# A change to a kernel

A Trainium2 kernel in Tile for eight cores. Each change is traced through the code before it is run; then its result is given, and at the end why.

## The reference

~~~python
import numpy as np
import jax
import jax.numpy as jnp
def _softmax(x, axis=-1):
    return jax.nn.softmax(x, axis=axis)
def _gelu(x):
    return jax.nn.gelu(x, approximate=True)
def _silu(x):
    return jax.nn.silu(x)
def _sigmoid(x):
    return jax.nn.sigmoid(x)
def _layernorm(x, axis=-1, eps=1e-05):
    m = jnp.mean(x, axis=axis, keepdims=True)
    v = jnp.var(x, axis=axis, keepdims=True)
    return (x - m) / jnp.sqrt(v + eps)
def _scatter_add(tgt, idx, src, axis=0):
    return tgt.at[idx].add(src)
def _segment_sum(src, seg, n):
    return jax.ops.segment_sum(src, seg, n)
kernel_name = 'mk_xattn_ffn_d1_seqx_r2_7ed6f2'
def setup_float32(seed: int=0):
    np.random.seed(seed)
    _w = jnp.asarray
    def _rec_inputs():
        import jax
        import jax.numpy as jnp
        _rk = jax.random.key(0)
        x = -0.0002928 + 1 * jax.random.normal(jax.random.fold_in(_rk, 1), (16, 224, 512), jnp.float32)
        _lenS = 224 - jax.random.randint(jax.random.fold_in(_rk, 7), (16,), 0, max(1, 224 // 4) + 1, jnp.int32)
        _lenS2 = 750 - jax.random.randint(jax.random.fold_in(_rk, 8), (16,), 0, max(1, 750 // 4) + 1, jnp.int32)
        _ctx_1024P = jax.random.normal(jax.random.fold_in(_rk, 11), (16, 16, 512), jnp.float32)
        _ctx_1024c = jax.random.dirichlet(jax.random.fold_in(_rk, 511), 0.3 * jnp.ones((16,), jnp.float32), (16, 750))
        _ctx_1024t = jnp.einsum('bsk,bkd->bsd', _ctx_1024c, _ctx_1024P)
        _ctx_1024t = _ctx_1024t * jax.lax.rsqrt(jnp.mean(jnp.square(_ctx_1024t)) + 1e-12) * 0.953939
        ctx_1024 = -1.39393e-06 + 0.999914 * (_ctx_1024t + 0.3 * jax.random.normal(jax.random.fold_in(_rk, 611), (16, 750, 512), jnp.float32))
        return (x, ctx_1024)
    x, ctx_1024 = _rec_inputs()
    def _L0_xattn_setup():
        import jax, jax.numpy as jnp
        import numpy as np
        EMBED_DIM = 512
        NUM_HEADS = 16
        HEAD_DIM = EMBED_DIM // NUM_HEADS
        key = jax.random.key(0)
        ks = jax.random.split(key, 7)
        B, S, E = (2, 1024, EMBED_DIM)
        bound = float(np.sqrt(6.0 / (E + E)))
        mkw = lambda k: jax.random.uniform(k, (E, E), jnp.float32, -bound, bound)
        return {'query': jax.random.normal(ks[0], (B, S, E), jnp.float32), 'key': jax.random.normal(ks[1], (B, S, E), jnp.float32), 'value': jax.random.normal(ks[2], (B, S, E), jnp.float32), 'Wq': mkw(ks[3]), 'Wk': mkw(ks[4]), 'Wv': mkw(ks[5]), 'Wo': mkw(ks[6])}
    _L0_xattn_all = _L0_xattn_setup()
    _L0_xattn_in = {k: v for k, v in _L0_xattn_all.items() if k in ('Wq', 'Wk', 'Wv', 'Wo')}
    del _L0_xattn_all
    def _L0_ffn_setup():
        import jax, jax.numpy as jnp
        import numpy as np
        HIDDEN = 512
        FF = 2048
        N_EXPERTS = 8
        CAP_FACTOR = 1.0
        B, S = (4, 1024)
        STD = 0.02
        def _gelu(x):
            return x * 0.5 * (1.0 + jax.lax.erf(x / 1.41421))
        key = jax.random.key(0)
        ks = jax.random.split(key, 6)
        x = jax.random.normal(ks[0], (B, S, HIDDEN), dtype=jnp.float32)
        W_sw = jax.random.normal(ks[1], (HIDDEN, N_EXPERTS), dtype=jnp.float32) * STD
        b_sw = jnp.zeros((N_EXPERTS,), dtype=jnp.float32)
        W1 = jax.random.normal(ks[2], (N_EXPERTS, HIDDEN, FF), dtype=jnp.float32) * STD
        b1 = jnp.zeros((N_EXPERTS, FF), dtype=jnp.float32)
        W2 = jax.random.normal(ks[3], (N_EXPERTS, FF, HIDDEN), dtype=jnp.float32) * STD
        b2 = jnp.zeros((N_EXPERTS, HIDDEN), dtype=jnp.float32)
        return {'x': x, 'W_sw': W_sw, 'b_sw': b_sw, 'W1': W1, 'b1': b1, 'W2': W2, 'b2': b2}
    _L0_ffn_all = _L0_ffn_setup()
    _L0_ffn_in = {k: v for k, v in _L0_ffn_all.items() if k in ('W_sw', 'b_sw', 'W1', 'b1', 'W2', 'b2')}
    del _L0_ffn_all
    return {'x': x, 'ctx_1024': ctx_1024, 'L0_xattn_Wq': _L0_xattn_in['Wq'], 'L0_xattn_Wk': _L0_xattn_in['Wk'], 'L0_xattn_Wv': _L0_xattn_in['Wv'], 'L0_xattn_Wo': _L0_xattn_in['Wo'], 'L0_ffn_W_sw': _L0_ffn_in['W_sw'], 'L0_ffn_b_sw': _L0_ffn_in['b_sw'], 'L0_ffn_W1': _L0_ffn_in['W1'], 'L0_ffn_b1': _L0_ffn_in['b1'], 'L0_ffn_W2': _L0_ffn_in['W2'], 'L0_ffn_b2': _L0_ffn_in['b2']}
def reference_float32(x, ctx_1024, L0_xattn_Wq, L0_xattn_Wk, L0_xattn_Wv, L0_xattn_Wo, L0_ffn_W_sw, L0_ffn_b_sw, L0_ffn_W1, L0_ffn_b1, L0_ffn_W2, L0_ffn_b2):
    import jax
    import jax.numpy as jnp
    def _L0_xattn_ref(query, key, value, Wq, Wk, Wv, Wo):
        import jax, jax.numpy as jnp
        import numpy as np
        EMBED_DIM = 512
        NUM_HEADS = 16
        HEAD_DIM = EMBED_DIM // NUM_HEADS
        B, L, E = query.shape
        H, D = (NUM_HEADS, HEAD_DIM)
        scale = D ** (-0.5)
        q = (query @ Wq.T).reshape(B, L, H, D) * scale
        k = (key @ Wk.T).reshape(B, -1, H, D)
        v = (value @ Wv.T).reshape(B, -1, H, D)
        scores = jax.nn.sigmoid(jnp.einsum('blhd,bshd->bhls', q, k))
        o = jnp.einsum('bhls,bshd->blhd', scores, v).reshape(B, L, E)
        return o @ Wo.T
    def _L0_ffn_ref(x, W_sw, b_sw, W1, b1, W2, b2):
        import jax, jax.numpy as jnp
        import numpy as np
        HIDDEN = 512
        FF = 2048
        N_EXPERTS = 8
        CAP_FACTOR = 1.0
        B, S = (4, 1024)
        STD = 0.02
        def _gelu(x):
            return x * 0.5 * (1.0 + jax.lax.erf(x / 1.41421))
        Bb, Ss, D = x.shape
        T = Bb * Ss
        E = W1.shape[0]
        capacity = int(CAP_FACTOR * T / E)
        xf = x.reshape(T, D)
        logits = xf @ W_sw + b_sw
        probs = jax.nn.softmax(logits, axis=-1)
        pmax = jnp.max(probs, axis=-1)
        routes = jnp.argmax(probs, axis=-1)
        factor = pmax / jax.lax.stop_gradient(pmax)
        xs = xf * factor[:, None]
        onehot = jax.nn.one_hot(routes, E, dtype=jnp.int32)
        pos = jnp.cumsum(onehot, axis=0) - 1
        pos_tok = jnp.take_along_axis(pos, routes[:, None], axis=1)[:, 0]
        keep = pos_tok < capacity
        pos_safe = jnp.where(keep, pos_tok, capacity)
        buf = jnp.zeros((E, capacity + 1, D), dtype=xs.dtype)
        buf = buf.at[routes, pos_safe].set(xs)
        buf = buf[:, :capacity]
        h = _gelu(jnp.einsum('ecd,edf->ecf', buf, W1) + b1[:, None, :])
        expert_out = jnp.einsum('ecf,efd->ecd', h, W2) + b2[:, None, :]
        gathered = expert_out[routes, jnp.minimum(pos_tok, capacity - 1)]
        final = jnp.where(keep[:, None], gathered, xs)
        return final.reshape(Bb, Ss, D)
    x = x + _L0_xattn_ref(_layernorm(x, axis=-1), ctx_1024, ctx_1024, L0_xattn_Wq, L0_xattn_Wk, L0_xattn_Wv, L0_xattn_Wo)
    x = x + _L0_ffn_ref(_layernorm(x, axis=-1), L0_ffn_W_sw, L0_ffn_b_sw, L0_ffn_W1, L0_ffn_b1, L0_ffn_W2, L0_ffn_b2)
    return x
_drawn_inputs = setup_float32
def setup_float32(seed=0):
    import zlib
    import numpy as np
    out = dict(_drawn_inputs(seed))
    spreads = {'L0_ffn_b_sw': (0.0, 0.8), 'L0_ffn_b1': (0.0, 2.0), 'L0_ffn_b2': (0.0, 2.0)}
    factors = {'L0_ffn_W_sw': 8.0, 'L0_ffn_W1': 8.0, 'L0_ffn_W2': 8.0}
    for name, (base, spread) in spreads.items():
        noise = np.random.default_rng([zlib.crc32(name.encode()), seed]).standard_normal(out[name].shape)
        drawn = base * np.exp(spread * noise) if base else spread * noise
        out[name] = jnp.asarray(drawn.astype(out[name].dtype))
    for name, factor in factors.items():
        out[name] = (out[name] * factor).astype(out[name].dtype)
    return out
def setup_inputs():
    return {k: jnp.asarray(v).astype(jnp.bfloat16) for k, v in setup_float32(0).items()}
def reference(**inputs):
    out = reference_float32(**{k: v.astype(jnp.float32) for k, v in inputs.items()})
    return jax.tree.map(lambda v: v.astype(jnp.bfloat16), out)
~~~

## The kernel

This version passes the check below. Parts that the changes do not touch are left out, as marked.

~~~python
import concourse.bass as bass
from concourse import masks, mybir
BF = mybir.dt.bfloat16
F32 = mybir.dt.float32
I32 = mybir.dt.int32
U32 = mybir.dt.uint32
ACT = mybir.ActivationFunctionType
ALU = mybir.AluOpType
ENG = mybir.EngineType
R8 = ("core_a", "core_b", "hbm")
D = 512
NB = 2
L = 224
ST = 6
SK = 125
TT = 4
TP = 112
NT = 32
FF = 2048
E = 8
DW = D // 2
ROW = DW + 2
BIG = 8192.0
QN = (128, 128, 128, 64)
# ... lines 25 to 34 left out
def kernel(tc, ins, outs):
    nc = tc.nc
    out = outs[0].rearrange("b l d -> (b l) d")
    x = ins["x"].rearrange("b l d -> (b l) d")
    ctx = ins["ctx_1024"].rearrange("b s d -> (b s) d")
    wd = {n: ins["L0_xattn_W" + n] for n in "kqvo"}
    wsw = ins["L0_ffn_W_sw"]
    bsw = ins["L0_ffn_b_sw"]
    w1 = ins["L0_ffn_W1"].rearrange("e d f -> (e d) f")
# ... lines 44 to 96 stand in the diff
    nc.sync.dma_start(out=w2_sb[:], in_=w2.rearrange("(k p) d -> p k d", p=128))
    ident = cp.tile([128, 128], BF, name="ident")
    ones = cp.tile([128, 128], BF, name="ones")
    G.memset(ones[:], 1.0)
    G.affine_select(out=ident[:], in_=ones[:], pattern=[[1, 128]], compare_op=ALU.is_equal, fill=0.0, base=0, channel_multiplier=-1)
    mhalf = cp.tile([128, 1], F32, name="mhalf")
    G.memset(mhalf[:], -0.5)
    tri = cp.tile([128, 128], BF, name="tri")
    G.affine_select(out=tri[:], in_=ones[:], pattern=[[1, 128]], compare_op=ALU.is_ge, fill=0.0, base=0, channel_multiplier=-1)
    warm = cp.tile([1, 1], F32, name="warm")
    S.activation(out=warm[:], in_=mhalf[:1], func=ACT.Sigmoid)
    def late_consts():
        c = {}
# ... lines 110 to 128 stand in the diff
    kT = ep.tile([128, 4, NB, ST, SK], BF, name="kT")
    v_sb = ep.tile([SK, NB, ST, D], BF, name="v_sb")
    qT = cp.tile([128, 4, NB, L], BF, name="qT")
    oT = cp.tile([128, 4, NB, L], BF, name="oT")
    def copy_v(o, i):
        V.tensor_copy(out=o, in_=i)
    def copy_s(o, i):
        S.copy(out=o, in_=i)
    def copy_g(o, i):
        G.tensor_copy(out=o, in_=i)
    def small(shape, dt, name):
        return psm.tile(shape, dt, name=name, tag="small")
    def big(shape, dt, name):
        return pb.tile(shape, dt, name=name, tag="big")
    def transpose_w(n, m, alloc=small, cp_=copy_v):
        ps = alloc([128, 4, 128], BF, "ps_t")
        for i in range(4):
            P.transpose(ps[:, i], w_sb[n][:, m, i * 128:(i + 1) * 128], ident[:])
        cp_(wT[n][:, :, m * 128:(m + 1) * 128], ps[:])
# ... lines 148 to 154 stand in the diff
        V.bn_stats(out=st[:n], in_=src)
        mv = wp.tile([128, 2], F32, name="mv_" + nm, tag="mv", bufs=4)
        V.bn_aggr(out=mv[:n], in_=st[:n])
        ve = wp.tile([128, 1], F32, name="ve_" + nm, tag="ve", bufs=4)
        V.tensor_scalar(out=ve[:n], in0=mv[:n, 1:2], scalar1=1e-5, scalar2=None, op0=ALU.add)
        rs = wp.tile([128, 1], F32, name="rs_" + nm, tag="rs", bufs=4)
        G.tensor_tensor(out=rs[:n], in0=ve[:n], in1=mhalf[:n], op=ALU.pow)
        return mv, ve, rs
    def transpose_rows(dst, src, n, alloc=small, cp_=copy_v):
        ps = alloc([128, 4, 128], BF, "ps_r")
        for i in range(4):
            P.transpose(ps[:, i, :n], src[:, i * 128:(i + 1) * 128], ident[:n, :n])
        cp_(dst, ps[:, :, :n])
    xln = {}
    def x_stats(j):
        xln[j] = ln_stats(x_sb[:, j], TP, "x")
    def x_norm(j):
        mv, _, rs = xln.pop(j)
        xn = wp.tile([TP, D], BF, name="xn", bufs=2)
        V.tensor_scalar(out=xn[:], in0=x_sb[:, j], scalar1=mv[:TP, 0:1], scalar2=rs[:TP], op0=ALU.subtract, op1=ALU.mult)
        xln[j] = xn
    def x_t(j, alloc=small, cp_=copy_v):
        transpose_rows(xnT[:, :, j, :], xln.pop(j), TP, alloc, cp_)
    def proj_k(b, m, hf, alloc=small, cp_=copy_v):
        ps = alloc([128, 3 * SK], F32, "ps_k")
        for i in range(4):
            P.matmul(ps[:], lhsT=wT["k"][:, i, m * 128:(m + 1) * 128], rhs=ctxT[:, i, b, hf * 3:hf * 3 + 3, :], start=(i == 0), stop=(i == 3))
        cp_(kT[:, m, b, hf * 3:hf * 3 + 3, :], ps[:])
    def proj_v(b, t, alloc=small):
        ps = alloc([SK, D], F32, "ps_v")
        for i in range(4):
            P.matmul(ps[:], lhsT=ctxT[:, i, b, t, :], rhs=wT["v"][:, i, :], start=(i == 0), stop=(i == 3))
        copy_v(v_sb[:, b, t, :], ps[:])
    def proj_q(m, b, alloc=small, cp_=copy_v):
        ps = alloc([128, L], F32, "ps_q")
        for i in range(4):
            P.matmul(ps[:], lhsT=wT["q"][:, i, m * 128:(m + 1) * 128], rhs=xnT[:, i, 2 * b:2 * b + 2, :], start=(i == 0), stop=(i == 3))
        cp_(qT[:, m, b], ps[:])
    pts = {}
    def scores(g):
        b, m, tp = g // 12, (g % 12) // 3, g % 3
        scs = [big([SK, 2, 512], F32, "sc") for _ in range(2)]
        for t2 in range(2):
            for hh in range(4):
                P.matmul(
                    scs[hh // 2][:, hh % 2, t2 * L:(t2 + 1) * L],
                    lhsT=kT[hh * 32:(hh + 1) * 32, m, b, tp * 2 + t2, :],
                    rhs=qT[hh * 32:(hh + 1) * 32, m, b, :],
                    start=True, stop=True,
# ... lines 204 to 210 stand in the diff
    def av(g):
        b, m, tp = g // 12, (g % 12) // 3, g % 3
        if tp == 0:
            o_ps[0] = small([128, L], F32, "o_ps")
        for t2 in range(2):
            t = tp * 2 + t2
            for hh in range(4):
                P.matmul(
                    o_ps[0][hh * 32:(hh + 1) * 32, :],
                    lhsT=v_sb[:, b, t, m * 128 + hh * 32:m * 128 + (hh + 1) * 32],
                    rhs=pts[g][hh // 2][:, hh % 2, t2, :],
                    start=(t == 0), stop=(t == ST - 1),
                )
# ... lines 224 to 341 stand in the diff
            for t in range(6):
# ... lines 343 to 362 stand in the diff
        left = sum(w[0] for w in work)
        budget = left / max(1, n_slots - 1 - g)
        used = 0
        while work and (work[0][1] <= g or used < budget) and work[0][2] <= g:
            ns, due, first, f = work.pop(0)
            f()
# ... lines 369 to 445 stand in the diff
    copy_v(b1T[:], b1ps[:])
    hTs, x1g = {}, {}
    def ffn_in(q):
        n = QN[q]
        gT = lp.tile([128, 4, 128], BF, name="gT")
        transpose_rows(gT[:, :, :n], xg[q][:n, :DW].bitcast(BF), n)
        hT = lp.tile([128, 16, 128], BF, name="hT")
        for f in range(16):
            ps = big([128, 128], F32, "ps_h")
            for i in range(4):
                P.matmul(ps[:, :n], lhsT=w1_sb[:, i, f * 128:(f + 1) * 128], rhs=gT[:, i, :n], start=(i == 0), stop=(i == 3))
            S.activation(out=hT[:, f, :n], in_=ps[:, :n], func=ACT.Gelu, bias=b1T[:, f:f + 1])
        hTs[q] = hT
# ... lines 459 to 476 stand in the diff
                out=out, out_offset=bass.IndirectOffsetOnAxis(ap=idx_all[:, i, q:q + 1].bitcast(U32), axis=0),
                in_=rows_all[q][:, i, :], in_offset=None,
                bounds_check=E * TT * TP - 1, oob_is_err=False,
            )
            if scattered:
                tc.declare_no_dep(ins_.ins, group="scatter", reason="scattered rows are disjoint")
# ... lines 483 to 493 stand in the diff
    late_cm.__exit__(None, None, None)
~~~

## The check

Each version is built for the chip and then run in the instruction-level simulator with its race detector on. The run must end, and the outputs must be finite and agree with the reference within bounds. A version can fail by a data race, a semaphore race, a deadlock, NaN or inf, wrong values, a read of memory that it has not written, or a refusal by the build. The simulator fills memory that was never written with NaN and refuses most reads of bytes that still belong to an earlier tile. Tile gives a tile its slot at its first write; tiles of one tag take their slots in the order in which the code first writes them, while other ready work may be reordered; a deadlock over slots is found when the kernel is built.

## Change 1, to the kernel above

~~~diff
--- before.py
+++ after.py
@@ -44,53 +44,53 @@
     b1 = ins["L0_ffn_b1"].rearrange("e f -> (e f)")
     w2 = ins["L0_ffn_W2"].rearrange("e f d -> (e f) d")
     b2 = ins["L0_ffn_b2"]
-    xr = nc.dram_tensor("xr", [NB, E, 2, TP, ROW], I32)
+    xr = nc.dram_tensor("xr", [E, TT, TP, ROW], I32)
     with (
         tc.sbuf_pool(name="const", bufs=1) as cp,
         tc.sbuf_pool(name="work", bufs=3) as wp,
         tc.psum_pool(name="ps_big", bufs=3) as pb,
         tc.psum_pool(name="ps_small", bufs=2) as psm,
     ):
-        rmsg = cp.tile([TP, E, TT + 1], F32, name="rmsg")
+        rcnt = cp.tile([2 * E, E], BF, name="rcnt")
+        ridx = cp.tile([128, E, 4], F32, name="ridx")
         idx_all = cp.tile([128, 8, 4], I32, name="idx_all")
         rows_all = [cp.tile([128, QN[q] // 16, D], BF, name="rows_all%d" % q) for q in range(4)]
         with (
             tc.collective(
                 replica_groups=GROUPS,
-                shared_outs=[xr[:, :, :, :, :], rmsg[:], idx_all[:]] + [r[:] for r in rows_all],
-                sems=8,
+                shared_outs=[xr[:, :, :, :], rcnt[:], ridx[:], idx_all[:]] + [r[:] for r in rows_all],
+                sems=9,
             ) as cc,
             tc.manual_schedule(engines={ENG.PE, ENG.Activation, ENG.DVE, ENG.Pool}),
         ):
-            _body(tc, nc, cc, cp, wp, pb, psm, out, x, ctx, wd, wsw, bsw, w1, b1, w2, b2, xr, rmsg, idx_all, rows_all)
-def _body(tc, nc, cc, cp, wp, pb, psm, out, x, ctx, wd, wsw, bsw, w1, b1, w2, b2, xr, rmsg, idx_all, rows_all):
+            _body(tc, nc, cc, cp, wp, pb, psm, out, x, ctx, wd, wsw, bsw, w1, b1, w2, b2, xr, rcnt, ridx, idx_all, rows_all)
+def _body(tc, nc, cc, cp, wp, pb, psm, out, x, ctx, wd, wsw, bsw, w1, b1, w2, b2, xr, rcnt, ridx, idx_all, rows_all):
     V, S, P, G = nc.vector, nc.scalar, nc.tensor, nc.gpsimd
+    pid = nc.vector.partition_id()
     early_cm = tc.sbuf_pool(name="early", bufs=1)
     ep = early_cm.__enter__()
-    w_sb = {n: ep.tile([128, 4, D], BF, name="w_sb_" + n) for n in "kqvo"}
+    w_sb = {n: ep.tile([128, 4, D], BF, name="w_sb_" + n) for n in "kqv"}
     wv_ = {n: wd[n].rearrange("(m p) i -> p m i", p=128) for n in "kqvo"}
-    ctx_sb = ep.tile([SK, NB, ST, D], BF, name="ctx_sb")
+    ctx_sb = [ep.tile([SK, ST, D], BF, name="ctx_sb%d" % b, tag="ctx_sb") for b in range(1)]
     ctx_v = ctx.rearrange("(b p t) d -> p b t d", b=NB, t=ST)
     x_sb = cp.tile([TP, TT, D], BF, name="x_sb")
     x_v = x.rearrange("(j p) d -> p j d", p=TP)
     nc.sync.dma_start(out=w_sb["k"][:, 0], in_=wv_["k"][:, 0])
     nc.scalar.dma_start(out=x_sb[:, 0:2], in_=x_v[:, 0:2])
-    nc.sync.dma_start(out=ctx_sb[:, 0], in_=ctx_v[:, 0])
+    nc.sync.dma_start(out=ctx_sb[0][:], in_=ctx_v[:, 0])
     nc.scalar.dma_start(out=w_sb["q"][:, 0], in_=wv_["q"][:, 0])
     nc.sync.dma_start(out=w_sb["v"][:], in_=wv_["v"])
     nc.sync.dma_start(out=w_sb["k"][:, 1:], in_=wv_["k"][:, 1:])
     nc.sync.dma_start(out=w_sb["q"][:, 1:], in_=wv_["q"][:, 1:])
     nc.sync.dma_start(out=x_sb[:, 2:4], in_=x_v[:, 2:4])
-    nc.sync.dma_start(out=ctx_sb[:, 1], in_=ctx_v[:, 1])
-    nc.sync.dma_start(out=w_sb["o"][:], in_=wv_["o"])
     wsw_sb = cp.tile([128, 4, E], BF, name="wsw_sb")
     nc.sync.dma_start(out=wsw_sb[:], in_=wsw.rearrange("(k p) e -> p k e", p=128))
     bsw_sb = cp.tile([TP, E], BF, name="bsw_sb")
     nc.sync.dma_start(out=bsw_sb[:], in_=bsw[:].partition_broadcast(TP))
     b1_sb = cp.tile([16, 128], BF, name="b1_sb")
     nc.sync.dma_start(out=b1_sb[:], in_=b1.rearrange("(t p) -> t p", p=128))
-    b2_sb = cp.tile([1, D], BF, name="b2_sb")
-    nc.sync.dma_start(out=b2_sb[:], in_=b2[:, :])
+    b2_sb = cp.tile([128, D], BF, name="b2_sb")
+    nc.sync.dma_start(out=b2_sb[:], in_=b2[0, :].partition_broadcast(128))
     w1_sb = cp.tile([128, 4, FF], BF, name="w1_sb")
     nc.sync.dma_start(out=w1_sb[:], in_=w1.rearrange("(k p) f -> p k f", p=128))
     w2_sb = cp.tile([128, 16, D], BF, name="w2_sb")
@@ -110,19 +110,30 @@
         c["iota_e"] = cp.tile([TP, E], U32, name="iota_e")
         G.iota(c["iota_e"][:], pattern=[[1, E]], base=0, channel_multiplier=0)
         c["iota_p"] = cp.tile([TP, 128], BF, name="iota_p")
-        G.iota(c["iota_p"][:], pattern=[[1, 128]], base=0, channel_multiplier=0, allow_small_or_imprecise_dtypes=True)
+        G.iota(c["iota_p"][:], pattern=[[1, 128]], base=1, channel_multiplier=0, allow_small_or_imprecise_dtypes=True)
         c["thr"] = cp.tile([TP, 5], F32, name="thr")
-        G.iota(c["thr"][:], pattern=[[128, 5]], base=0, channel_multiplier=0, allow_small_or_imprecise_dtypes=True)
-        G.memset(c["thr"][:, 4:5], 448.0)
-        c["val"] = cp.tile([TP, NT, 3], F32, name="val")
-        G.iota(c["val"][:, :, 2].rearrange("p (c h j) -> p c h j", h=2, j=2), pattern=[[2 * TP, E], [2 * E * TP, NB], [TP, 2]], base=TP, channel_multiplier=0, allow_small_or_imprecise_dtypes=True)
-        G.iota(c["val"][:, :, 0], pattern=[[TP, NT]], base=TP, channel_multiplier=0, allow_small_or_imprecise_dtypes=True)
-        G.iota(c["val"][:, :, 1], pattern=[[0, NT]], base=0, channel_multiplier=1, allow_small_or_imprecise_dtypes=True)
-        c["onesf"] = cp.tile([TP, E], F32, name="onesf")
-        G.memset(c["onesf"][:], 1.0)
-        c["cum"] = cp.tile([TP, E + 1], F32, name="cum")
-        G.memset(c["cum"][:, 0:1], BIG - 1.0)
+        G.iota(c["thr"][:], pattern=[[128, 5]], base=1, channel_multiplier=0, allow_small_or_imprecise_dtypes=True)
+        G.memset(c["thr"][:, 4:5], 449.0)
+        c["row_p"] = cp.tile([TP, 1], F32, name="row_p")
+        G.iota(c["row_p"][:], pattern=[[0, 1]], base=0, channel_multiplier=1, allow_small_or_imprecise_dtypes=True)
+        tab = cp.tile([TP, NT], F32, name="tab")
+        G.iota(tab[:], pattern=[[TP, NT]], base=TP, channel_multiplier=0, allow_small_or_imprecise_dtypes=True)
+        c["row_t"] = cp.tile([TP, TT], F32, name="row_t")
+        V.tensor_copy(out=c["row_t"][:], in_=tab[:, bass.ds(pid * TT, TT)])
+        low = cp.tile([2 * E, E, TP], BF, name="low")
+        G.memset(low[:], 1.0)
+        G.affine_select(out=low[:], in_=low[:], pattern=[[2, E], [0, TP]], compare_op=ALU.is_ge, fill=0.0, base=-1, channel_multiplier=-1)
+        c["lower"] = cp.tile([2 * E, TP], BF, name="lower")
+        V.tensor_copy(out=c["lower"][:], in_=low[:].rearrange("p r m -> p (r m)")[:, bass.ds(pid * TP, TP)])
+        c["pick"] = cp.tile([TP, 2, 2], BF, name="pick")
+        G.memset(c["pick"][:], 0.0)
+        for h in range(2):
+            G.memset(c["pick"][:, h, h:h + 1], 1.0)
+        for q in range(4):
+            G.memset(xg[q][:], 0)
         return c
+    xg = [cp.tile([128, ROW], I32, name="xg%d" % q) for q in range(4)]
+    bt = cp.tile([TP, 2, E, ROW], I32, name="bt")
     wT = {n: cp.tile([128, 4, D], BF, name="wT_" + n) for n in "kqvo"}
     ctxT = ep.tile([128, 4, NB, ST, SK], BF, name="ctxT")
     xnT = cp.tile([128, 4, TT, TP], BF, name="xnT")
@@ -148,7 +159,7 @@
     def transpose_ctx(b, i, alloc=small, cp_=copy_v):
         ps = alloc([128, 6, 128], BF, "ps_t")
         for t in range(ST):
-            P.transpose(ps[:, t, :SK], ctx_sb[:, b, t, i * 128:(i + 1) * 128], ident[:SK, :SK])
+            P.transpose(ps[:, t, :SK], ctx_sb[b][:, t, i * 128:(i + 1) * 128], ident[:SK, :SK])
         cp_(ctxT[:, i, b], ps[:, :, :SK])
     def ln_stats(src, n, nm):
         st = wp.tile([128, 6], F32, name="st_" + nm, tag="st", bufs=4)
@@ -204,7 +215,7 @@
                 )
         pts[g] = []
         for hp in range(2):
-            pt = wp.tile([SK, 2, 2, L], BF, name="pt", bufs=14)
+            pt = wp.tile([SK, 2, 2, L], BF, name="pt", bufs=12)
             S.activation(out=pt[:].rearrange("p a b l -> p a (b l)"), in_=scs[hp][:, :, :2 * L], func=ACT.Sigmoid, scale=32.0 ** -0.5)
             pts[g].append(pt)
     o_ps = {}
@@ -224,118 +235,164 @@
         del pts[g]
         if tp == 2:
             copy_v(oT[:, m, b, :], o_ps[0][:])
-    x1f = cp.tile([TP, TT, D], F32, name="x1f")
+    x1f = cp.tile([TP, 2, D], F32, name="x1f")
     xrow = cp.tile([TP, TT, ROW], I32, name="xrow")
     onehot = cp.tile([TP, TT, E], BF, name="onehot")
     csum = cp.tile([TP, E], F32, name="csum")
-    fin = {}
     K = {}
     def router_consts():
         ps = small([TP, E], F32, "ps_c")
         for i in range(4):
             P.matmul(ps[:], lhsT=ones[:, :TP], rhs=wsw_sb[:, i, :], start=(i == 0), stop=(i == 3))
         copy_v(csum[:], ps[:])
-    def fin_a(j, alloc, copy_eng):
-        b, lh = j // 2, j % 2
-        ps = alloc([TP, D], F32, "ps_wo")
-        for m in range(4):
-            P.matmul(ps[:], lhsT=oT[:, m, b, lh * TP:(lh + 1) * TP], rhs=wT["o"][:, m, :], start=(m == 0), stop=(m == 3))
-        V.tensor_tensor(out=x1f[:, j], in0=ps[:], in1=x_sb[:, j], op=ALU.add)
-        x1b = wp.tile([TP, D], BF, name="x1b", bufs=2)
-        copy_eng(x1b[:], x1f[:, j])
-        fin[j] = (x1b, ln_stats(x1f[:, j], TP, "y"))
-    def fin_b(j, alloc, norm_on_act):
-        x1b, (mv, ve, rs) = fin[j]
-        x1T = wp.tile([128, 4, TP], BF, name="x1T", bufs=2)
-        transpose_rows(x1T[:], x1b, TP, alloc)
-        meta = xrow[:, j, DW:].bitcast(F32)
-        if norm_on_act:
-            nmr = wp.tile([TP, 1], F32, name="nmr", bufs=2)
-            V.scalar_tensor_tensor(out=nmr[:], in0=mv[:TP, 0:1], scalar=-1.0, in1=rs[:TP], op0=ALU.mult, op1=ALU.mult)
-            S.activation(out=xrow[:, j, :DW].bitcast(BF), in_=x1f[:, j], func=ACT.Identity, bias=nmr[:], scale=rs[:TP])
-            G.tensor_tensor(out=meta[:, 0:1], in0=ve[:TP], in1=rs[:TP], op=ALU.mult)
-            G.tensor_copy(out=meta[:, 1:2], in_=mv[:TP, 0:1])
-        else:
-            G.tensor_scalar(out=xrow[:, j, :DW].bitcast(BF), in0=x1f[:, j], scalar1=mv[:TP, 0:1], scalar2=rs[:TP], op0=ALU.subtract, op1=ALU.mult)
-            G.tensor_tensor(out=meta[:, 0:1], in0=ve[:TP], in1=rs[:TP], op=ALU.mult)
-            G.tensor_copy(out=meta[:, 1:2], in_=mv[:TP, 0:1])
-        fin[j] = (x1T, mv, rs)
-    def send_rows(j):
-        cc.remote_dma_broadcast_einops(xr[j // 2, :, j % 2], xrow[:, j], remote_sem=cc.sems[j // 2], repeat="R p d -> S R p d")
-    def fin_c(j, alloc):
-        x1T, mv, rs = fin.pop(j)
-        lps = alloc([TP, E], F32, "lps")
-        for i in range(4):
-            P.matmul(lps[:], lhsT=x1T[:, i, :], rhs=wsw_sb[:, i, :], start=(i == 0), stop=(i == 3))
-        lt = wp.tile([TP, E], F32, name="lt")
-        V.scalar_tensor_tensor(out=lt[:], in0=csum[:], scalar=mv[:TP, 0:1], in1=lps[:], op0=ALU.mult, op1=ALU.subtract)
-        lu = wp.tile([TP, E], F32, name="lu")
-        V.tensor_scalar(out=lu[:], in0=lt[:], scalar1=rs[:TP], scalar2=-1.0, op0=ALU.mult, op1=ALU.mult)
-        lg = wp.tile([TP, E], F32, name="lg")
-        V.tensor_tensor(out=lg[:], in0=lu[:], in1=bsw_sb[:], op=ALU.add)
-        mx = wp.tile([TP, 8], F32, name="mx")
-        V.max(out=mx[:], in_=lg[:])
-        ix = wp.tile([TP, 8], U32, name="ix")
-        V.max_index(out=ix[:], in_max=mx[:], in_values=lg[:])
-        V.tensor_tensor(out=onehot[:, j], in0=K["iota_e"][:], in1=ix[:, 0:1].to_broadcast([TP, E]), op=ALU.is_equal)
+    class Half:
+        def __init__(self, b):
+            self.b = b
+            self.x1b = [wp.tile([TP, D], BF, name="x1b", bufs=2) for _ in range(2)]
+            self.x1T = [wp.tile([128, 4, TP], BF, name="x1T", bufs=2) for _ in range(2)]
+            self.mv = cp.tile([TP, 2, 2], F32, name="mv%d" % b)
+            self.st = cp.tile([TP, 2, 6], F32, name="st%d" % b)
+            self.x1 = [None, None]
+        def wo(self, lh, ps, m0, m1):
+            for m in range(m0, m1):
+                P.matmul(ps, lhsT=oT[:, m, self.b, lh * TP:(lh + 1) * TP], rhs=wT["o"][:, m, :], start=(m == 0), stop=False)
+            if m1 == 4:
+                P.matmul(ps, lhsT=ident[:TP, :TP], rhs=x_sb[:, 2 * self.b + lh], start=False, stop=True)
+        def stats(self, lh, src):
+            V.bn_stats(out=self.st[:, lh], in_=src)
+        def scales(self):
+            b, mv = self.b, self.mv
+            for lh in range(2):
+                V.bn_aggr(out=mv[:, lh], in_=self.st[:, lh])
+            ve = cp.tile([TP, 2], F32, name="ve%d" % b)
+            V.tensor_scalar(out=ve[:], in0=mv[:, :, 1], scalar1=1e-5, scalar2=None, op0=ALU.add)
+            self.rs = cp.tile([TP, 2], F32, name="rs%d" % b)
+            G.tensor_tensor(out=self.rs[:], in0=ve[:], in1=mhalf[:TP, 0:1].to_broadcast([TP, 2]), op=ALU.pow)
+            meta = xrow[:, 2 * b:2 * b + 2, DW:].bitcast(F32)
+            V.tensor_copy(out=meta[:, :, 1], in_=mv[:, :, 0])
+            t0 = cp.tile([TP, 2, E], F32, name="t0%d" % b)
+            V.tensor_tensor(out=t0[:], in0=csum[:].unsqueeze(1).to_broadcast([TP, 2, E]), in1=mv[:, :, 0:1].to_broadcast([TP, 2, E]), op=ALU.mult)
+            V.tensor_tensor(out=meta[:, :, 0], in0=ve[:], in1=self.rs[:], op=ALU.mult)
+            t1 = cp.tile([TP, 2, E], F32, name="t1%d" % b)
+            V.tensor_tensor(out=t1[:], in0=bsw_sb[:].unsqueeze(1).to_broadcast([TP, 2, E]), in1=meta[:, :, 0:1].to_broadcast([TP, 2, E]), op=ALU.mult)
+            self.off = cp.tile([TP, 2, E], F32, name="off%d" % b)
+            V.tensor_tensor(out=self.off[:], in0=t0[:], in1=t1[:], op=ALU.subtract)
+            self.nmr = cp.tile([TP, 2], F32, name="nmr%d" % b)
+            V.scalar_tensor_tensor(out=self.nmr[:], in0=mv[:, :, 0], scalar=-1.0, in1=self.rs[:], op0=ALU.mult, op1=ALU.mult)
+        def norm(self, lh, src, on_act):
+            dst = xrow[:, 2 * self.b + lh, :DW].bitcast(BF)
+            if on_act:
+                S.activation(out=dst, in_=src, func=ACT.Identity, bias=self.nmr[:, lh:lh + 1], scale=self.rs[:, lh:lh + 1])
+            else:
+                G.tensor_scalar(out=dst, in0=src, scalar1=self.rs[:, lh:lh + 1], scalar2=self.nmr[:, lh:lh + 1], op0=ALU.mult, op1=ALU.add)
+        def transposes(self, lh, alloc, cp_):
+            transpose_rows(self.x1T[lh][:], self.x1b[lh], TP, alloc, cp_)
+        def logits(self):
+            lps = small([TP, 2, E], F32, "lps")
+            for lh in range(2):
+                for i in range(4):
+                    P.matmul(lps[:, lh], lhsT=self.x1T[lh][:, i, :], rhs=wsw_sb[:, i, :], start=(i == 0), stop=(i == 3))
+            lg = cp.tile([TP, 2, E], F32, name="lg%d" % self.b)
+            V.tensor_tensor(out=lg[:], in0=lps[:], in1=self.off[:], op=ALU.subtract)
+            mx = cp.tile([TP, 2, 8], F32, name="mx%d" % self.b)
+            ix = cp.tile([TP, 2, 8], U32, name="ix%d" % self.b)
+            for lh in range(2):
+                V.max(out=mx[:, lh], in_=lg[:, lh])
+            for lh in range(2):
+                V.max_index(out=ix[:, lh], in_max=mx[:, lh], in_values=lg[:, lh])
+            V.tensor_tensor(out=onehot[:, 2 * self.b:2 * self.b + 2], in0=K["iota_e"][:].unsqueeze(1).to_broadcast([TP, 2, E]), in1=ix[:, :, 0:1].to_broadcast([TP, 2, E]), op=ALU.is_equal)
+        def send(self, lh):
+            j = 2 * self.b + lh
+            cc.remote_dma_broadcast_einops(xr[:, j], xrow[:, j], remote_sem=cc.sems[self.b], repeat="R p d -> S R p d")
+    halves = [None, None]
+    def fin0_a(lh):
+        if lh == 0:
+            halves[0] = Half(0)
+        hf = halves[0]
+        ps = small([TP, D], F32, "ps_wo")
+        hf.wo(lh, ps[:], 0, 4)
+        copy_v(x1f[:, lh], ps[:])
+        copy_g(hf.x1b[lh][:], x1f[:, lh])
+        hf.stats(lh, x1f[:, lh])
+    def fin0_b():
+        hf = halves[0]
+        hf.scales()
+        for lh in range(2):
+            hf.norm(lh, x1f[:, lh], False)
+            hf.send(lh)
     def baseline_load(h):
-        bt = lp.tile([128, 14, ROW], I32, name="bt", bufs=1)
-        G.dma_start(out=bt[:], in_=xr[h].rearrange("c j p d -> (c j p) d").rearrange("(q n) d -> q n d", n=14))
-        return bt
-    def baseline_store(h, bt, on_act):
-        dst = out.rearrange("(c h r) d -> h c (r d)", c=8, h=2)[h]
-        yt = lp.tile([128, 14, D], BF, name="yt", bufs=1)
-        mt = bt[:, :, DW:].bitcast(F32)
-        sp1 = lp.tile([128, 14, 1], F32, name="sp1", bufs=1)
-        V.tensor_scalar(out=sp1[:], in0=mt[:, :, 0:1], scalar1=1.0, scalar2=None, op0=ALU.add)
-        for n in range(14):
+        for j in range(2):
+            nc.sync.dma_start(out=bt[:, j], in_=xr[:, 2 * h + j].rearrange("c p d -> p c d"))
+    def baseline(h, on_act):
+        dst = out.rearrange("(c h j p) d -> h j p c d", c=E, h=NB, j=2)[h]
+        sp1 = wp.tile([TP, 2, E, 1], F32, name="sp1", bufs=1)
+        mt = bt[:, :, :, DW:].bitcast(F32)
+        for j in range(2):
             if on_act:
-                S.activation(out=yt[:, n], in_=bt[:, n, :DW].bitcast(BF), func=ACT.Identity, scale=sp1[:, n], bias=mt[:, n, 1:2])
+                S.add(sp1[:, j], mt[:, j, :, 0:1], 1.0)
             else:
-                V.tensor_scalar(out=yt[:, n], in0=bt[:, n, :DW].bitcast(BF), scalar1=sp1[:, n], scalar2=mt[:, n, 1:2], op0=ALU.mult, op1=ALU.add)
-        for c in range(8):
-            nc.sync.dma_start(out=dst[c].rearrange("(u k) -> u k", u=16), in_=yt[16 * c:16 * c + 16].rearrange("u n d -> u (n d)"))
+                V.tensor_scalar(out=sp1[:, j], in0=mt[:, j, :, 0:1], scalar1=1.0, scalar2=None, op0=ALU.add)
+            for c in range(E):
+                y = bt[:, j, c, :DW].bitcast(BF)
+                if on_act:
+                    S.activation(out=y, in_=y, func=ACT.Identity, scale=sp1[:, j, c], bias=mt[:, j, c, 1:2])
+                else:
+                    V.tensor_scalar(out=y, in0=y, scalar1=sp1[:, j, c], scalar2=mt[:, j, c, 1:2], op0=ALU.mult, op1=ALU.add)
+                if c % 4 == 3:
+                    nc.sync.dma_start(out=dst[j, :, c - 3:c + 1], in_=bt[:, j, c - 3:c + 1, :DW].bitcast(BF))
     transpose_w("k", 0, big)
     x_stats(0)
     x_stats(1)
     x_norm(0)
     x_norm(1)
-    x_t(0, big, copy_s)
-    x_t(1, big, copy_s)
-    for i in range(4):
-        transpose_ctx(0, i, big, copy_s if i % 2 else copy_v)
+    transpose_ctx(0, 0, big, copy_s)
+    transpose_ctx(0, 1, big, copy_s)
+    x_t(0, big, copy_v)
+    x_t(1, big, copy_v)
+    transpose_ctx(0, 2, big, copy_s)
+    transpose_ctx(0, 3, big, copy_v)
     transpose_w("q", 0, big)
     proj_k(0, 0, 0, big, copy_s)
     proj_q(0, 0, big)
     proj_k(0, 0, 1, big, copy_s)
+    ctx_sb.append(ep.tile([SK, ST, D], BF, name="ctx_sb1", tag="ctx_sb"))
+    nc.sync.dma_start(out=ctx_sb[1][:], in_=ctx_v[:, 1])
     K.update(late_consts())
+    def load_wo():
+        w_sb["o"] = ep.tile([128, 4, D], BF, name="w_sb_o", tag="w_sb_v")
+        nc.sync.dma_start(out=w_sb["o"][:], in_=wv_["o"])
     work = []
     def add(ns, due, f, first=0):
         work.append((ns, due, first, f))
     for m in range(4):
         add(240, 99, lambda m=m: transpose_w("v", m))
+    add(0, 99, load_wo)
     for t in range(2):
         add(1050, 99, lambda t=t: proj_v(0, t))
     for m in range(1, 4):
-        add(240, 3 * m - 1, lambda m=m: transpose_w("k", m))
-        add(240, 3 * m - 1, lambda m=m: transpose_w("q", m))
-        add(770, 3 * m - 1, lambda m=m: proj_k(0, m, 0))
-        add(770, 3 * m - 1, lambda m=m: proj_k(0, m, 1))
-        add(460, 3 * m - 1, lambda m=m: proj_q(m, 0))
+        due = 3 * m - 2
+        add(240, due, lambda m=m: transpose_w("k", m))
+        add(240, due, lambda m=m: transpose_w("q", m))
+        add(770, due, lambda m=m: proj_k(0, m, 0))
+        add(460, due, lambda m=m: proj_q(m, 0))
+        add(770, due, lambda m=m: proj_k(0, m, 1))
         if m == 1:
             for t in range(2, 6):
-                add(1050, 99, lambda t=t: proj_v(0, t))
+                add(1050, 4, lambda t=t: proj_v(0, t))
+                if t in (3, 4):
+                    add(0, 99, lambda t=t: x_stats(t - 1))
         if m == 2:
-            add(0, 99, lambda: (x_stats(2), x_stats(3)))
-            add(0, 99, lambda: (x_norm(2), x_norm(3)))
+            add(0, 99, lambda: x_norm(2))
+            add(0, 99, lambda: x_norm(3))
+    for i in range(4):
+        add(360, 10, lambda i=i: transpose_ctx(1, i))
     for j in (2, 3):
-        add(240, 11, lambda j=j: x_t(j))
-    for i in range(4):
-        add(360, 11, lambda i=i: transpose_ctx(1, i))
+        add(240, 10, lambda j=j: x_t(j))
     for m in range(4):
-        for hf in range(2):
-            add(770, 11 + 3 * m, lambda m=m, hf=hf: proj_k(1, m, hf))
-        add(460, 11 + 3 * m, lambda m=m: proj_q(m, 1))
+        due = 10 + 3 * m
+        add(770, due, lambda m=m: proj_k(1, m, 0))
+        add(460, due, lambda m=m: proj_q(m, 1))
+        add(770, due, lambda m=m: proj_k(1, m, 1))
         if m == 0:
             for mm in range(4):
                 add(240, 99, lambda mm=mm: transpose_w("o", mm))
@@ -343,20 +400,19 @@
                 add(1050, 99, lambda t=t: proj_v(1, t))
             add(60, 99, router_consts)
         if m == 1:
-            for j in range(2):
-                add(1050, 99, lambda j=j: fin_a(j, small, copy_g), first=15)
+            for lh in range(2):
+                add(1300, 99, lambda lh=lh: fin0_a(lh), first=15)
         if m == 2:
-            for j in range(2):
-                add(240, 99, lambda j=j: (fin_b(j, small, False), send_rows(j)))
-        if m == 3:
-            for j in range(2):
-                add(100, 99, lambda j=j: fin_c(j, small))
+            add(0, 99, fin0_b)
+            for lh in range(2):
+                add(240, 99, lambda lh=lh: halves[0].transposes(lh, small, copy_v))
+            add(200, 99, lambda: halves[0].logits())
     n_slots = 24
     todo = []
     for g in range(n_slots):
         scores(g)
         todo.append(g)
-        if g >= 7:
+        if g >= 5:
             if len(todo) > 3:
                 for _ in range(3):
                     av(todo.pop(0))
@@ -369,77 +425,85 @@
             used += ns
     while work:
         work.pop(0)[3]()
+    cc.wait_inc(cc.sems[0], 32, acquire=[xr[:, 0:2]])
+    baseline_load(0)
+    h1 = halves[1] = Half(1)
+    wps = big([TP, 2, 512], F32, "wps")
+    while len(todo) > 3:
+        av(todo.pop(0))
+    for lh in range(2):
+        h1.wo(lh, wps[:, lh], 0, 3)
     for q in todo:
         av(q)
+    for lh in range(2):
+        h1.wo(lh, wps[:, lh], 3, 4)
     S.activation(out=warm[:], in_=mhalf[:1], func=ACT.Gelu)
     early_cm.__exit__(None, None, None)
     late_cm = tc.sbuf_pool(name="late", bufs=2, reuse_waits="tile")
     lp = late_cm.__enter__()
-    fin_a(2, big, copy_s)
-    fin_a(3, big, copy_s)
-    fin_b(2, big, True)
-    fin_b(3, big, True)
-    fin_c(2, small)
-    fin_c(3, small)
-    cc.wait_inc(cc.sems[0], 32, acquire=[xr[0]])
-    bl0 = baseline_load(0)
-    baseline_store(0, bl0, True)
-    cps = small([TP, TT + 1, E], F32, "cps")
-    for j in range(TT + 1):
-        last = min(j, TT - 1)
-        for jj in range(last + 1):
-            P.matmul(cps[:, j, :], lhsT=(tri if jj == j else ones)[:TP, :TP], rhs=onehot[:, jj, :], start=(jj == 0), stop=(jj == last))
-    msg = cp.tile([TP, E, TT + 1], F32, name="msg")
-    V.scalar_tensor_tensor(out=msg[:, :, :TT].rearrange("p e j -> p j e"), in0=cps[:, :TT, :], scalar=BIG, in1=onehot[:], op0=ALU.subtract, op1=ALU.mult)
-    copy_v(msg[:, :, TT], cps[:, TT, :])
-    cc.remote_dma_broadcast_einops(rmsg[:], msg[:], remote_sem=cc.sems[2], rearrange="R p S j -> S p R j")
-    send_rows(2)
-    send_rows(3)
-    cc.wait_inc(cc.sems[2], 16, acquire=[rmsg[:]])
-    cum = K["cum"]
-    V.tensor_tensor_scan(out=cum[:, 1:], data0=K["onesf"][:], data1=rmsg[:, :, TT], initial=BIG - 1.0, op0=ALU.mult, op1=ALU.add)
-    pos = cp.tile([TP, E, TT], F32, name="pos")
-    V.tensor_tensor(out=pos[:], in0=rmsg[:, :, :TT], in1=cum[:, :E].unsqueeze(2).to_broadcast([TP, E, TT]), op=ALU.add)
-    posf = pos[:].rearrange("p e j -> p (e j)")
-    ge = cp.tile([TP, NT, 5], F32, name="ge")
-    V.tensor_tensor(out=ge[:], in0=posf.unsqueeze(2).to_broadcast([TP, NT, 5]), in1=K["thr"][:].unsqueeze(1).to_broadcast([TP, NT, 5]), op=ALU.is_ge)
-    nq = cp.tile([TP, NT], F32, name="nq")
+    for lh in range(2):
+        copy_s(h1.x1b[lh][:], wps[:, lh])
+        h1.stats(lh, wps[:, lh])
+    for lh in range(2):
+        h1.transposes(lh, big, copy_v)
+    h1.scales()
+    h1.logits()
+    for lh in range(2):
+        h1.norm(lh, wps[:, lh], True)
+    cnt_ps = small([2, E], F32, "cnt_ps")
+    for j in range(TT):
+        P.matmul(cnt_ps[:], lhsT=K["pick"][:, j // 2, :], rhs=onehot[:, j, :], start=(j == 0), stop=(j == TT - 1))
+    cnt = cp.tile([2, E], BF, name="cnt")
+    copy_v(cnt[:], cnt_ps[:])
+    cc.remote_dma_broadcast_einops(rcnt[:], cnt[:], remote_sem=cc.sems[2], repeat="R h e -> S (R h) e")
+    h1.send(0)
+    h1.send(1)
+    cps = small([TP, TT, E], F32, "cps")
+    P.matmul(cps[:], lhsT=tri[:TP, :TP], rhs=onehot[:], start=True, stop=False)
+    for j in range(1, TT):
+        P.matmul(cps[:, j:, :], lhsT=ones[:TP, :TP], rhs=onehot[:, j - 1:j, :].to_broadcast([TP, TT - j, E]), start=False, stop=False)
+    cc.wait_inc(cc.sems[2], 16, acquire=[rcnt[:]])
+    P.matmul(cps[:], lhsT=K["lower"][:], rhs=rcnt[:].unsqueeze(1).to_broadcast([2 * E, TT, E]), start=False, stop=True)
+    u = cp.tile([TP, TT, E], F32, name="u")
+    V.tensor_tensor(out=u[:], in0=cps[:], in1=onehot[:], op=ALU.mult)
+    pos = cp.tile([TP, TT], F32, name="pos")
+    V.tensor_reduce(out=pos[:], in_=u[:], axis=mybir.AxisListType.X, op=ALU.add)
+    ge = cp.tile([TP, TT, 5], F32, name="ge")
+    V.tensor_tensor(out=ge[:], in0=pos[:].unsqueeze(2).to_broadcast([TP, TT, 5]), in1=K["thr"][:].unsqueeze(1).to_broadcast([TP, TT, 5]), op=ALU.is_ge)
+    nq = cp.tile([TP, TT], F32, name="nq")
     V.tensor_reduce(out=nq[:], in_=ge[:, :, 1:4], axis=mybir.AxisListType.X, op=ALU.add)
-    pr = cp.tile([TP, NT], F32, name="pr")
-    V.scalar_tensor_tensor(out=pr[:], in0=nq[:], scalar=-128.0, in1=posf, op0=ALU.mult, op1=ALU.add)
-    mk = cp.tile([TP, NT, 4], F32, name="mk")
+    mk = cp.tile([TP, TT, 4], BF, name="mk")
     V.tensor_tensor(out=mk[:], in0=ge[:, :, 0:4], in1=ge[:, :, 1:5], op=ALU.subtract)
-    rh = cp.tile([TP, NT, 3, 4], BF, name="rh")
-    for k in (2, 0, 1):
-        V.tensor_tensor(out=rh[:, :, k], in0=mk[:], in1=K["val"][:, :, k:k + 1].to_broadcast([TP, NT, 4]), op=ALU.mult)
-    ips = small([128, 3, 4], F32, "ips")
-    for t in range(NT):
-        oh = lp.tile([TP, 128], BF, name="oh", bufs=10)
-        eng = G if t % 3 == 2 else V
-        eng.tensor_scalar(out=oh[:], in0=K["iota_p"][:], scalar1=pr[:, t:t + 1], scalar2=None, op0=ALU.is_equal)
-        P.matmul(ips[:], lhsT=oh[:], rhs=rh[:, t], start=(t == 0), stop=(t == NT - 1))
-    ig = cp.tile([128, 4], F32, name="ig")
-    V.tensor_scalar(out=ig[:], in0=ips[:, 2], scalar1=-float(TP), scalar2=None, op0=ALU.add)
-    idg = cp.tile([128, 4], I32, name="idg")
-    V.tensor_tensor(out=idg[:], in0=ig[:], in1=ips[:, 1], op=ALU.add)
+    pr = cp.tile([TP, TT], F32, name="pr")
+    V.scalar_tensor_tensor(out=pr[:], in0=nq[:], scalar=-128.0, in1=pos[:], op0=ALU.mult, op1=ALU.add)
+    rh = cp.tile([TP, TT, E, 4], BF, name="rh")
+    G.tensor_tensor(out=rh[:], in0=onehot[:].unsqueeze(3).to_broadcast([TP, TT, E, 4]), in1=mk[:].unsqueeze(2).to_broadcast([TP, TT, E, 4]), op=ALU.mult)
+    ips = small([128, E, 4], F32, "ips")
+    for j in range(TT):
+        for k in range(2):
+            oh = lp.tile([TP, 128], BF, name="oh", bufs=8)
+            V.tensor_scalar(out=oh[:], in0=K["iota_p"][:], scalar1=pr[:, j:j + 1], scalar2=(K["row_p"][:] if k else K["row_t"][:, j:j + 1]), op0=ALU.is_equal, op1=ALU.mult)
+            P.matmul(ips[:], lhsT=oh[:], rhs=rh[:, j], start=(j + k == 0), stop=(j == TT - 1 and k == 1))
+    midx = cp.tile([128, E, 4], F32, name="midx")
+    copy_v(midx[:], ips[:])
+    cc.remote_dma_broadcast_einops(ridx[:], midx[:], remote_sem=cc.sems[3], rearrange="R p S q -> S p R q")
+    cc.wait_inc(cc.sems[3], 16, acquire=[ridx[:]])
     ia = cp.tile([128, 4], F32, name="ia")
-    V.tensor_scalar(out=ia[:], in0=ips[:, 0], scalar1=-float(TP), scalar2=None, op0=ALU.add)
+    V.tensor_reduce(out=ia[:], in_=ridx[:].rearrange("p r q -> p q r"), axis=mybir.AxisListType.X, op=ALU.add)
     idx = cp.tile([128, 4], I32, name="idx")
-    V.tensor_tensor(out=idx[:], in0=ia[:], in1=ips[:, 1], op=ALU.add)
-    cc.wait_inc(cc.sems[1], 32, acquire=[xr[1]])
-    xr_rows = xr.rearrange("h c j p d -> (h c j p) d")
-    xg = [lp.tile([128, ROW], I32, name="xg%d" % q, bufs=1) for q in range(4)]
-    for q in range(4):
-        G.memset(xg[q][:], 0)
+    V.tensor_scalar(out=idx[:], in0=ia[:], scalar1=-float(TP), scalar2=None, op0=ALU.add)
+    cc.wait_inc(cc.sems[1], 32, acquire=[xr[:, 2:4]])
+    baseline(0, True)
+    xr_rows = xr.rearrange("c j p d -> (c j p) d")
     for q in range(4):
         n = QN[q]
         G.indirect_dma_start(
             out=xg[q][:n], out_offset=None, in_=xr_rows,
-            in_offset=bass.IndirectOffsetOnAxis(ap=idg[:n, q:q + 1].bitcast(U32), axis=0),
+            in_offset=bass.IndirectOffsetOnAxis(ap=idx[:n, q:q + 1].bitcast(U32), axis=0),
             bounds_check=E * TT * TP - 1, oob_is_err=False,
         )
-    cc.remote_dma_broadcast_einops(idx_all[:], idx[:], remote_sem=cc.sems[3], repeat="R (i p) q -> S (R p) i q", sizes={"p": 16})
-    cc.wait_inc(cc.sems[3], 16, acquire=[idx_all[:]])
+    cc.remote_dma_broadcast_einops(idx_all[:], idx[:], remote_sem=cc.sems[4], repeat="R (i p) q -> S (R p) i q", sizes={"p": 16})
+    cc.wait_inc(cc.sems[4], 16, acquire=[idx_all[:]])
     b1T = cp.tile([128, 16], F32, name="b1T")
     b1ps = small([128, 16], BF, "b1ps")
     P.transpose(b1ps[:], b1_sb[:], ident[:16, :16])
@@ -459,18 +523,18 @@
         mt = xg[q][:, DW:].bitcast(F32)
         xq = lp.tile([128, D], F32, name="xq")
         V.tensor_scalar(out=xq[:n], in0=xg[q][:n, :DW].bitcast(BF), scalar1=mt[:n, 0:1], scalar2=mt[:n, 1:2], op0=ALU.mult, op1=ALU.add)
+        V.tensor_tensor(out=xq[:n], in0=xq[:n], in1=b2_sb[:n], op=ALU.add)
         x1g[q] = xq
     def ffn_out(q):
         n = QN[q]
         ps = small([128, D], F32, "ps_y")
-        P.matmul(ps[:n], lhsT=ones[0:1, :n], rhs=b2_sb[:], start=True, stop=False)
         for f in range(16):
-            P.matmul(ps[:n], lhsT=hTs[q][:, f, :n], rhs=w2_sb[:, f, :], start=False, stop=(f == 15))
+            P.matmul(ps[:n], lhsT=hTs[q][:, f, :n], rhs=w2_sb[:, f, :], start=(f == 0), stop=(f == 15))
         yq = lp.tile([128, D], BF, name="yq", bufs=4)
         V.tensor_tensor(out=yq[:n], in0=ps[:n], in1=x1g[q][:n], op=ALU.add)
-        cc.remote_dma_broadcast_einops(rows_all[q][:], yq[:n], remote_sem=cc.sems[4 + q], repeat="R (i p) d -> S (R p) i d", sizes={"p": 16})
+        cc.remote_dma_broadcast_einops(rows_all[q][:], yq[:n], remote_sem=cc.sems[5 + q], repeat="R (i p) d -> S (R p) i d", sizes={"p": 16})
     def arrived(q):
-        cc.wait_inc(cc.sems[4 + q], 16, acquire=[rows_all[q][:]])
+        cc.wait_inc(cc.sems[5 + q], 16, acquire=[rows_all[q][:]])
     def scatter(q):
         for i in range(QN[q] // 16):
             ins_ = G.indirect_dma_start(
@@ -483,11 +547,11 @@
             tc.add_to_no_dep_group("scatter", ins_.ins)
             scattered.append(ins_)
     scattered = []
-    bl1 = baseline_load(1)
+    baseline_load(1)
     for q in range(4):
         ffn_in(q)
-        if q == 0:
-            baseline_store(1, bl1, False)
+        if q == 1:
+            baseline(1, False)
         ffn_out(q)
         arrived(q)
         scatter(q)
~~~

### Trace

1. Hunks in order.
   - Setup: `xr` becomes [E, TT, TP, ROW], `rmsg` is replaced by `rcnt` and `ridx`, and there are nine semaphores. `ctx_sb` and `w_sb["o"]` reuse slots of tags `ctx_sb` and `w_sb_v`, and `b2_sb` is broadcast to 128 rows.
   - Constants: one-based `iota_p` and `thr`; new `row_p`, `row_t`, `lower`, `pick`; `xg` and `bt` move to the const pool.
   - `transpose_ctx` indexes a list, and `pt` has 12 buffers instead of 14.
   - `Half` replaces `fin_a`, `fin_b` and `fin_c`. `baseline` works in place on `bt`.
   - The work list gets new dues. The tail uses `wps`, then count and index exchanges.
   - FFN: b2 is added on VectorE, and row semaphores shift to 5 to 8. The second baseline moves from `q == 0` to `q == 1`.

2. Does slot sharing in `ep` read the wrong bytes? `ctx_sb[1]` is first written after all four `transpose_ctx(0, ...)` calls have been issued. `load_wo` stands behind the four `transpose_w("v", m)` entries. Both old tiles have had their last reader by then, so neither wait is circular.

3. Do 12 `pt` slots suffice? At g = 5 `scores(5)` writes tiles 11 and 12, and then `av(0)` to `av(2)` run. At g = 6 `todo` is [3, 4, 5, 6], and 3 to 5 are drained. From then on at most four groups are live. Twelve are enough.

4. Is the projection work emitted before its readers, given that a due counts only at the head of the list? The total is 35220 ns.
   - g = 0: budget 1531; the v transposes, `load_wo` and `proj_v(0, 0)` are taken.
   - g = 1: budget 1509; `proj_v(0, 1)` and all of m = 1 go, since due 1 holds.
   - g = 2: `proj_v(0, 2)` and `proj_v(0, 3)`. g = 3: `proj_v(0, 4)` and `proj_v(0, 5)`. The first `av` is at g = 5, so `v_sb` is written.
   - g = 4 finishes m = 2 (needed at g = 6), and g = 6 finishes m = 3 (needed at 9).
   - Batch 1, m = 0 ends at g = 8 (needed at 12). `proj_v(1, 5)` is at g = 13, and `av(12)` at g = 15.
   - m = 1 ends at g = 14, m = 2 at 16, m = 3 at 19, each before its scores at 15, 18 and 21.
   - `fin0_a(0)` falls at g = 15, after `av(11)` at g = 12 and after `router_consts` and the o transposes.
   No read precedes its write.

5. Is the residual through PE sound? `wo` starts at m = 0 and ends with `lhsT=ident[:TP, :TP]` on `x_sb`. `wps` is [TP, 2, 512] F32, so each `lh` has its own bank. m = 0 to 2 is issued when `todo` holds only 21 to 23, and m = 3 after them. ScalarE copies and VectorE `bn_stats` touch the same bank, which the PSUM page of the Trainium skill calls a collision if simultaneous; both touch one tile, so Tile orders the pair.

6. Are the routes unchanged? `lg` = lps − (csum·mean − bsw·std), which is std times the old logit. As std is positive the argmax is unchanged. `meta` holds std and mean before `send` reads `xrow`.

7. Positions: `tri` gives an inclusive prefix, and the `ones` matmuls add `onehot[:, j-1]` to j and later. `low` keeps 2r − p − 1 ≥ 0, so `lower` takes counts of cores before pid. Counts per half are at most 224, exact in bf16. Position 128 gives nq 0 and pr 128; 129 gives nq 1 and pr 1; 449 gives an all-zero `mk`. Capacity 448 is kept.

8. Indices: `row_t` is 112·k with k ≤ 32, and 7·32 = 224 fits eight significant bits, so the bf16 product is exact. Summing `ridx` over cores and subtracting 112 gives the global row. An empty slot becomes −112, out of bounds as U32, so its `xg` row stays at the memset zero. `xr` flattened as (c j p) is the same global order, so one `idx` serves gather and scatter.

9. Semaphores: `sems[0]` and `sems[1]` each receive two broadcasts against a wait of 32. `sems[2]`, `[3]`, `[4]` and `[5+q]` each receive one against 16. Indices 0 to 8 fit `sems=9`, and each send precedes its wait in code.

10. `bt` is overwritten by `baseline_load(1)` after `baseline(0)` has stored from it. Both are tracked accesses to one tile, so the load follows the stores. In-place `y` has the same start and step on both sides.

11. Is the move of the second baseline harmless? In the passing code `if q == 0: baseline_store(1, bl1, False)` stands before `ffn_out(0)`, `arrived(0)` and `scatter(0)`, so every baseline store into `out` precedes every scatter. Now the loop runs as follows.
    - q = 0: `ffn_in(0)`, `ffn_out(0)`, `arrived(0)`, `scatter(0)`. The scatter issues `G.indirect_dma_start(out=out, ...)` with `idx_all[:, i, 0:1]` for the first 128 positions of every expert.
    - q = 1: `ffn_in(1)`, then `baseline(1, False)`, which stores `bt` to `dst[j, :, c - 3:c + 1]`.
    - q = 2 and 3: only later positions are scattered.

12. Do the two row sets overlap? `dst` for h = 1 is rows c·448 + 224 to c·448 + 447 for all eight c. Scatter 0 writes the first 128 tokens per expert in global order, up to 1024 rows. An expert at an average share gets about 56 of each 448 tokens, so its first 128 run over about two cores, with rows 224 to 447 among them. Even for a popular expert only 128 of 448 tokens would be covered quickly, but the others must reach past row 223 to fill. The sets overlap on hundreds of rows.

13. Which write wins? Only scatters join `declare_no_dep(..., group="scatter")`; the baseline store is not in that group. Tile therefore sees a write after a write to `out` and holds the baseline stores behind `scatter(0)`. There is an order, so no race, but it is the wrong one: the stores replace expert results by x·(std + 1) + mean, the value for dropped tokens. No later scatter names those rows again, since each token has one position.

14. The replaced term is an expert output, with weights scaled by 8 and b2 of spread 2, against the normalised row. The difference is of the size of the values themselves, on a sizable share of rows.

15. Forecast: the rest of the rewrite closes, while the move from `q == 0` to `q == 1` leaves finite but wrong rows of half 1 on every schedule that keeps the tracked order. A data race would come first only if Tile did not track `out` between the two kinds of DMA, which nothing printed suggests. Wrong values are expected.

Verdict before the run: it gives wrong values (chance of passing: 4 in 100).

### Result

The version gave wrong values.

~~~text
AssertionError: relative error 3.975603e-02 > 2e-2
assert 0.039756031008897484 < 0.02
~~~

## Trying a fix

Steps 11 to 13 found it: `baseline(1, False)` at `q == 1` follows `scatter(0)`. Its tracked stores drop expert results on roughly 450 of 3584 rows. The large residual dilutes that loss, which fits 0.03975 against the bound 2e-2. Baseline stores must precede every scatter.

~~~diff
--- before.py
+++ after.py
@@ -551,5 +551,5 @@
     for q in range(4):
         ffn_in(q)
-        if q == 1:
+        if q == 0:
             baseline(1, False)
         ffn_out(q)
~~~

At `q == 0` the call stands behind `ffn_in(0)` and ahead of `scatter(0)`, so the tracked order lets every expert row overwrite its baseline. `baseline_load(1)` is already issued before the loop, and the call takes no tile from `lp`, so no new slot wait arises. The remaining risk is a smaller numeric fault that this error hid; the size of the error fits the lost rows alone. Chance of passing: 88 in 100.

The patched version passed the check.

The pass bears out that one line was at fault, and the numbers settled nothing more: the share of overwritten rows and the dilution by the residual are estimates that no run measured. The patched version was not run on a chip. The patch cures the fault with the order that the program needs. It gives up the later place of `baseline(1, False)`, behind `ffn_in(1)`; the rest of the rewrite stands. The printed code shows no second place to mend.

## Why change 1 failed

The rule comes from the code: a row's default must be written before any scatter to that row, because a token has one position and no later scatter restores it. Before the change `if q == 0:` kept this, ahead of `scatter(0)`. Tile keeps whichever order is written, so tracking gave no protection.

A chip would be harmed too, since the program itself orders the overwrite.

The trace in hindsight. The forecast was right. Steps 11 to 13 decided it: the move past `scatter(0)`, the row overlap, and the tracked order in which the store wins.

Step 14 overstates: "The difference is of the size of the values themselves". Old and new rows both contain x1, because z·(std + 1) + mean is x1 + z, with z the normalised row. They differ only by the expert output minus z, and the check measured 0.0398 in all.

Recounted and sound: the total of 35220, budgets 1531 and 1509, the `pt` slots, thresholds 1, 129, 257, 385, 449, and row values up to 32·112.

The patched version passes with the lines of steps 2 to 10 unchanged, so those doubts are settled for the simulator.

To carry over. When a default store to an output is moved among scatters that overwrite part of it, check that every default store still precedes the first scatter touching its rows; dependency tracking preserves whichever order is written.
